# A change to a kernel

A Trainium2 kernel in raw Bass. Each change is traced through the code before it is run; then its result is given, and at the end why.

## The inputs

From the reference program:

~~~python
kernel_name = 'mk_xattn_ffn_d1_seqx_r8_5f9640'
~~~

The reference program's inputs, by name, type and shape:

~~~text
x: float32 [64, 128, 128]
ctx_768: float32 [64, 77, 96]
L0_xattn_W_d2v: float32 [128, 96]
L0_xattn_b_d2v: float32 [128]
L0_xattn_W_img: float32 [128, 128]
L0_xattn_b_img: float32 [128]
L0_xattn_W_txt: float32 [128, 128]
L0_xattn_b_txt: float32 [128]
L0_xattn_W_att0: float32 [64, 128]
L0_xattn_b_att0: float32 [64]
L0_xattn_W_att1: float32 [64, 128]
L0_xattn_b_att1: float32 [64]
L0_xattn_W_f1: float32 [512, 256]
L0_xattn_b_f1: float32 [512]
L0_xattn_W_f2: float32 [128, 512]
L0_xattn_b_f2: float32 [128]
L0_ffn_router_w: float32 [8, 128]
L0_ffn_W1: float32 [8, 128, 512]
L0_ffn_b1: float32 [8, 512]
L0_ffn_W2: float32 [8, 512, 128]
L0_ffn_b2: float32 [8, 128]
~~~

## The kernel

This version passes the check below. Parts that the changes do not touch are left out, as marked.

~~~python
from contextlib import ExitStack
import numpy as np
import concourse.bass as bass
from concourse import mybir
F32 = mybir.dt.float32
BF16 = mybir.dt.bfloat16
I32 = mybir.dt.int32
I16 = mybir.dt.int16
ALU = mybir.AluOpType
ACT = mybir.ActivationFunctionType
AX = mybir.AxisListType.X
P = 128
B = 64
S = 128
E = 128
CT = 77
DC = 96
KV = 64
FF = 512
NC = FF // P
NX = 8
T = B * S
# ... lines 23 to 28 left out
CAP = int(np.ceil(T / NX * 1.25))
TILES = T // P
# ... lines 31 to 35 left out
QUARTER = 4
# ... lines 37 to 39 left out
QC = 4 * CP
NP = 4
PC = B * CT // NP
XP = 8
OWN = (0, 3, 6)
AG = 5
GR = 4
# ... lines 47 to 54 stand in the diff
COUNTS = (E * DC, E * E, E * E, KV * E, KV * E, FF * 2 * E, E * FF)
D2V, IMG, TXT, ATT0, ATT1, F1, F2 = range(7)
NSMALL = 7 + NC + 3
Q_CTX, Q_VIS, Q_IMG, Q_X, Q_CAT, Q_H = range(6)
def wait(eng, sem, value):
    if not isinstance(value, int) or value > 0:
        eng.wait_ge(sem, value)
# ... lines 62 to 65 left out
def for_loop(eng, start, end, body):
    with eng.Fori(start, end) as i:
        body(i)
class Chain:
    def __init__(self, eng, sem):
        self.eng, self.sem, self.base, self.count = eng, sem, 0, 0
    def link(self, ins):
        ins.then_inc(self.sem, 1)
        self.count += 1
    def join(self):
        self.eng.wait_ge(self.sem, self.base + self.count)
    def loop(self, start, end, per, body):
        first = self.base + self.count
        with self.eng.Fori(start, end) as i:
            self.base, self.count = (i - start) * per + first, 0
            body(i)
            assert self.count == per, self.count
        self.base, self.count = first + (end - start) * per, 0
def xattn_moe(nc, x, ctx_in, weights, biases, router_w, W1, b1, W2, b2, out):
    rows = nc.dram_tensor("token_rows", (T, XW), F32).ap()
    with ExitStack() as stack:
        def sb(name, shape, dtype=F32):
            return stack.enter_context(nc.sbuf_tensor(name, shape, dtype))
        def sem(name):
            return stack.enter_context(nc.semaphore(name))
        psum = stack.enter_context(nc.psum_tensor("psum", [P, 8, 512], F32))
        ident = sb("ident", [P, P])
        ident_b = sb("ident_b", [P, P], BF16)
        ones = sb("ones", [P, P])
        ones_b = sb("ones_b", [P, P], BF16)
        not_before_b = sb("not_before_b", [P, P], BF16)
        same_expert = sb("same_expert", [P, P])
# ... lines 98 to 104 stand in the diff
        part_no = sb("part_no", [P, 1])
        rank8 = sb("rank8", [P, NX])
        seg = sb("seg", [P, NX * B])
        wsum = sb("wsum", [P, 7])
        ws = sb("ws", [P, 7])
        wlim = sb("wlim", [P, 2, 7])
        wT = sb("wT", [P, 3 * P], BF16)
# ... lines 112 to 123 left out
        scale = sb("scale", [P, 7])
# ... lines 125 to 127 left out
        big = sb("big", [P, T])
        tok_b = sb("tok_b", [P, T], BF16)
        xqT = sb("xqT", [P, T], BF16)
# ... lines 131 to 144 left out
        ctx_q = tok_b[0:CP, 0:CJ * DC]
# ... lines 146 to 161 left out
        u = [v[:, :].bitcast(F32).rearrange("p (c n) -> p c n", c=NC) for v in (tok_b, xqT)]
# ... lines 163 to 166 left out
        hint = [v[:, 0:G * GT].bitcast(I16).rearrange("p (g c n) -> p g c n", g=G, c=2) for v in (keys, big)]
        hrun = [feat[:, n * GT:(n + 1) * GT].bitcast(I16).rearrange("p (c n) -> p c n", c=2) for n in range(2)]
        def route(n):
            return big[:, n * 512:(n + 1) * 512]
# ... lines 171 to 185 left out
        w1_now = [feat[:, n * FF:(n + 1) * FF] for n in range(DEPTH)]
        b1_now = [sb(f"b1_now{n}", [P, NC]) for n in range(DEPTH)]
        src_of = sb("src_of", [P, TILES], I32)
        expert_of = sb("expert_of", [1, PASSES], I32)
        slot_of = sb("slot_of", [1, PASSES], I32)
        in_pass = sb("in_pass", [P, PASSES])
# ... lines 192 to 204 stand in the diff
        t64 = [sb(f"t64_{n}", [P, B]) for n in range(6)]
        t64i = [sb(f"t64i_{n}", [P, B], I32) for n in range(3)]
        hot_row = xqT[:, :].rearrange("p (t r) -> p t r", t=B)
        hot_tile = feat[:, :].bitcast(BF16)[:, 0:B * 2 * TILES].rearrange("p (t a c) -> p t a c", t=B, a=2)
        hot = qb[:, 0:B * TILES].rearrange("p (t c) -> p t c", t=B)
        s_ctx = [sem(f"ctx_loaded{n}") for n in range(NP)]
# ... lines 211 to 214 left out
        s_const = sem("constants_made")
# ... lines 216 to 283 left out
        s_ltc = sem("logitsT_copied")
        s_rw = sem("router_centred")
        s_lg = sem("logits_ready")
        s_rows = sem("rows_stored")
        s_d = sem("logits_less_max")
        s_ex = sem("logits_exp")
# ... lines 290 to 299 stand in the diff
        s_ht = sem("one_hot_tiles_ready")
        s_hr = sem("one_hot_rows_ready")
        s_hp = sem("tiles_weighted")
        s_inv_mm = sem("one_hots_used")
        s_idx = sem("indices_ready")
        s_g = [sem(f"gathered{n}") for n in range(TURNS)]
# ... lines 306 to 318 left out
        s_dve = sem("vector_chain")
# ... lines 320 to 322 left out
        def bank(n, width=512, rows_=P):
            return psum[0:rows_, n, 0:width]
        def bank_b(n):
            return psum[:, n, :].bitcast(BF16)
        def c4(i):
            return bass.ds(i * GC, GC)
        def g4(i):
            return bass.ds(i * GT, GT)
        def attention_steps(loop, step):
            for t in range(GR - 1):
                step(t, t, t)
            loop(1, G // GR, lambda r: [step(r * GR + (n - 1), (n - 1) % GR, G - 2) for n in range(GR)])
            for t in range(G - 1, G + 3):
                step(t, t % GR, t)
        def hidden_steps(loop, step):
            for t in range(-1, 5):
                step(t, t % 2, t)
            loop(0, (G - 6) // 2, lambda r: [step(r * 2 + (5 + n), (5 + n) % 2, G - 2) for n in range(2)])
# ... lines 341 to 344 left out
        def _(sp):
# ... lines 346 to 366 left out
            for l in range(2):
                for v in ktok[l]:
                    sp.dma_start(v[CT:CT + 1, :].rearrange("p (a k) -> p a k", k=KV),
                                 biases[ATT0 + l].unsqueeze(0).unsqueeze(1).to_broadcast([1, 2 * GB, KV])
# ... lines 371 to 383 left out
        def _(pool):
            pool.memset(ident[:, :], 0.0).then_inc(s_cc, 1)
            pool.memset(ident_b[:, :], 0.0).then_inc(s_cc, 1)
            pool.memset(not_before_b[:, :], 0.0).then_inc(s_cc, 1)
            pool.memset(same_expert[:, :], 0.0).then_inc(s_cc, 1)
            pool.memset(seg[:, :], 1.0).then_inc(s_cc, 1)
            pool.memset(ones[:, :], 1.0).then_inc(s_const, 1)
            pool.memset(ones_b[:, :], 1.0).then_inc(s_const, 1)
            pool.memset(magic[:, :], MAGIC).then_inc(s_const, 1)
            pool.memset(wsum[:, :], 0.0).then_inc(s_const, 1)
            pool.memset(amax[:, :], 0.0).then_inc(s_const, 1)
            pool.memset(rw_wide[:, :], 0.0).then_inc(s_const, 1)
            for k in range(7):
                pool.memset(inv_counts[:, k:k + 1], 1.0 / COUNTS[k]).then_inc(s_const, 1)
            pool.wait_ge(s_cc, 5)
            for m in (ident, ident_b):
                pool.affine_select(out=m[:, :], in_=m[:, :], compare_op=ALU.not_equal, fill=1.0, base=0,
                                   pattern=[[-1, P]], channel_multiplier=1).then_inc(s_const, 1)
            pool.affine_select(out=not_before_b[:, :], in_=not_before_b[:, :], compare_op=ALU.is_gt, fill=-1.0, base=0,
                               pattern=[[1, P]], channel_multiplier=-1).then_inc(s_const, 1)
            for d in range(-(P // NX) + 1, P // NX):
                pool.affine_select(out=same_expert[:, :], in_=same_expert[:, :], compare_op=ALU.not_equal, fill=1.0,
                                   base=NX * d, pattern=[[-1, P]], channel_multiplier=1).then_inc(s_cc, 1)
# ... lines 407 to 418 stand in the diff
                pool.memset(v[:, :], 1.0).then_inc(s_p1, 1)
            pool.iota(pass_no[:, :], pattern=[[1, PASSES]], base=0, channel_multiplier=0,
                      allow_small_or_imprecise_dtypes=True).then_inc(s_const, 1)
            pool.iota(tile_no_b[:, :], pattern=[[1, TILES]], base=0, channel_multiplier=0,
                      allow_small_or_imprecise_dtypes=True).then_inc(s_const, 1)
            pool.iota(row_no_b[:, :], pattern=[[1, P]], base=0, channel_multiplier=0,
                      allow_small_or_imprecise_dtypes=True).then_inc(s_const, 1)
            pool.iota(part_no[:, :], pattern=[[0, 1]], base=0, channel_multiplier=1,
                      allow_small_or_imprecise_dtypes=True).then_inc(s_const, 1)
# ... lines 428 to 431 left out
            for n, new in enumerate(parts[1:]):
                wide = n + 2 <= CT // 11
                dst, old = (so_far, so_far if n else parts[0]) if wide else (
                    avg[:, :], avg[:, :] if n + 2 > CT // 11 + 1 else so_far[:, :, 0])
                pool.tensor_tensor(dst, old, new, ALU.add).then_inc(s_avg, 1)
                pool.wait_ge(s_avg, n + 1)
            def norm(l, i, n):
                pool.wait_ge(s_r[l], i + 1)
                pr = prob[l][n % 2]
                pool.tensor_tensor(pr, pr, arec[:, l, :].unsqueeze(2).to_broadcast([P, GB, CT]), ALU.mult
                                   ).then_inc(s_p[l], 1)
            def residual(i):
                xr = xall[:, bass.ds(i * GB, GB), 0:E]
                pool.tensor_tensor(xr, xr, bf2[:, :].unsqueeze(1).to_broadcast([P, GB, E]), ALU.add).then_inc(s_res, 1)
# ... lines 446 to 458 left out
            def gather(t):
                wait(pool, s_prep, t - RING + NX)
                wait(pool, s_g[t % TURNS], 16 * (t // TURNS))
                pool.indirect_dma_start(xring[:, t % RING, :], None, rows,
                                        bass.IndirectOffsetOnAxis(ap=src_of[:, t:t + 1], axis=0)
                                        ).then_inc(s_g[t % TURNS], 16)
            def scatter(t):
                pool.wait_ge(s_y, t + NX)
                wait(pool, s_o[t % TURNS], 16 * (t // TURNS))
                pool.indirect_dma_start(out_rows, bass.IndirectOffsetOnAxis(ap=src_of[:, t:t + 1], axis=0),
# ... lines 469 to 477 left out
        def _(act):
            def linear(src_bank, dst, k, b):
                return act.activation(dst, src_bank, ACT.Identity, bias=bcol[:, b:b + 1], scale=scale[:, k:k + 1])
# ... lines 481 to 485 left out
            def scale_up(dst, src, k, done):
                act.activation(dst, src, ACT.Identity, bias=magic[0:dst.shape[0], :],
                               scale=inv[0:dst.shape[0], k:k + 1]).then_inc(done, 1)
            act.wait_ge(s_const, 15)
            act.activation(warm[:, :], magic[0:1, :], ACT.Identity, scale=0.0)
# ... lines 491 to 498 left out
            act.copy(attT[:, :, :, :], bank_b(0)[:, 3 * P:4 * P].rearrange("p (l k) -> p l k", l=2)
                     .unsqueeze(2).to_broadcast([P, 2, 2, KV])).then_inc(s_wT, 1)
# ... lines 501 to 516 left out
            act.copy(rw_wide[:, P - NX:P], psum[:, 7, 0:NX]).then_inc(s_rw, 1)
            act.wait_ge(s_var, 1)
            act.activation(tmp[:, 3, :], tmp[:, 2, :], ACT.Sqrt).then_inc(s_std, 1)
            def normalise(n):
                act.wait_ge(s_rs0, 2)
                for t in range(n * XP, (n + 1) * XP):
                    m = act.activation(xn[:, t, :], xall[:, t, 0:E], ACT.Identity, bias=tmp[:, 0, t:t + 1],
                                       scale=xall[:, t, E + 1:E + 2])
# ... lines 525 to 537 left out
            def scale_tokens(k, done):
                act.wait_ge(s_inv, k + 1)
                w = T // XP
                for n in range(XP):
                    if n not in OWN:
                        scale_up(big[:, w * n:w * n + w], big[:, w * n:w * n + w], k, done)
            act.activation(warm[:, :], magic[0:1, :], ACT.Exp, scale=0.0)
            scale_tokens(Q_X, s_xs)
            w = T // XP
# ... lines 547 to 559 left out
            def key_tokens(i, n):
                act.wait_ge(s_kt, i + 1)
                for l in range(2):
                    wait(act, s_av[l], i - (GR - 2) if l else i)
                    v = bank(7, GB * P, CT).rearrange("p (b l k) -> p b l k", b=GB, l=2)[:, :, l:l + 1, :]
                    m = act.activation(ktok[l][n % (GR if l else 2)][0:CT, :].rearrange("p (b a k) -> p b a k", b=GB, a=2),
                                       v.to_broadcast([CT, GB, 2, KV]), ACT.Copy,
                                       scale=scale[0:CT, ATT0 + l:ATT0 + l + 1])
                m.then_inc(s_ktc, 1)
            def exp(l, i, n):
                act.wait_ge(s_sub[l], i + 2)
                pr = prob[l][n % 2]
                act.activation(pr, pr, ACT.Exp, scale=float(E) ** -0.5).then_inc(s_e[l], 1)
# ... lines 573 to 594 left out
            with act.Fori(0, G // 2) as r:
                for n in range(2):
                    for pair in range(2):
                        act.wait_ge(s_h, (r * 2 + n) * 2 + (pair + 1))
                        act.copy(hint[pair][:, bass.ds(r * 2 + n, 1), :, :].rearrange("p g c n -> p (g c) n"),
                                 psum[:, 4 * n + 2 * pair:4 * n + 2 * pair + 2, :]).then_inc(s_hcp, 1)
            act.wait_ge(s_sc, 6)
            def relu(h, c):
                products = hint[c // 2][:, 2 * h:2 * h + 2, c % 2, :]
                act.activation(u[h % 2][:, c, :].rearrange("p (g n) -> p g n", g=2), products, ACT.Relu,
                               bias=h_bias[:, c:c + 1], scale=h_scale[:, :]).then_inc(s_relu, 1)
# ... lines 606 to 621 left out
                if h + 1 < HS:
                    relu(h + 1, 2)
                    relu(h + 1, 3)
                if h >= 1:
                    x1T_out(2 * h - 1)
            act.wait_ge(s_lt, G)
# ... lines 628 to 634 stand in the diff
                               scale=part_no[:, :])
                for q in range(i * HT, (i + 1) * HT, QUARTER):
                    m = act.activation(hot_tile[:, q:q + QUARTER, 1, :], hot[:, q:q + QUARTER, :], ACT.Copy,
                                       scale=float(q // QUARTER))
                m.then_inc(s_hp, 1)
            def gathered_out(a):
# ... lines 641 to 648 left out
            def hidden_out(a):
                act.wait_ge(s_l1, a + 1)
                wait(act, s_l2, a - (DEPTH - 1))
                for c in range(NC):
                    m = act.activation(hT[a % DEPTH][:, P * c:P * c + P], bank(2 + a % 2)[:, P * c:P * c + P],
                                       ACT.Relu, bias=b1_now[a % DEPTH][:, c:c + 1])
# ... lines 655 to 664 left out
        def _(pe):
            pe.sem_inc(s_trc, 2)
            pe.sem_inc(s_mmc, 2)
            def spread_max(k):
                pe.wait_ge(s_amax, k + 1)
                pe.transpose(psum[0:1, 7, 0:P], amax[:, k:k + 1], ident[:, :]).then_inc(s_grow, 1)
                pe.wait_ge(s_gm, k + 1)
                pe.matmul(psum[:, 7, P + k:P + k + 1], ones[0:1, :], gmax[0:1, k:k + 1],
                          start=True, stop=True).then_inc(s_gcol, 1)
            pe.wait_ge(s_const, 15)
            spread_max(Q_CTX)
            pe.wait_ge(s_wsum, 7)
            pe.matmul(bank(6, 7), ones[:, :], wsum[:, :], start=True, stop=True).then_inc(s_wtot, 1)
# ... lines 678 to 703 left out
            pe.transpose(bank(7, NX + NX * NC), small_w[:, :], ident[0:NX + NX * NC, 0:NX + NX * NC]).then_inc(s_wtr, 1)
            def linears(first, w, src, pieces=None):
                for n in range(NQ):
                    pe.wait_ge(s_mmc, first + n + 1)
                    if pieces is not None:
# ... lines 709 to 722 left out
            w = T // XP
            for n in range(XP):
                pe.wait_ge(s_xq, n + 1)
                for j in range(B // XP):
                    m = pe.transpose(bank_b(n)[:, P * j:P * j + P], tok_b[:, w * n + P * j:w * n + P * j + P],
# ... lines 728 to 754 left out
            def turn(l, i, n):
                pe.wait_ge(s_p[l], i + 1)
                pe.wait_ge(s_pt[l], i + 1)
                for b in range(GB):
                    m = pe.transpose(bank(3 + l, 512, CT)[:, P * b:P * b + P], prob[l][n % 2][:, b, :], ident[:, :])
# ... lines 760 to 799 left out
            def hidden(i, c, b):
                pe.matmul(bank(b), f1T[:, 0, P * c:P * c + P], tok_b[:, g4(i)], start=True, stop=False)
                return pe.matmul(bank(b).rearrange("p (b s) -> p b s", b=GB), f1T[:, 1, P * c:P * c + P],
                                 avg_q[:, bass.ds(i * GB, GB)].unsqueeze(2).to_broadcast([P, GB, S]),
# ... lines 804 to 812 left out
            with pe.Fori(0, G // 2) as r:
# ... lines 814 to 825 left out
            def turn_x1(i):
                pe.wait_ge(s_x1, i + 1)
                wait(pe, s_x2c, i - 1)
                for b in range(GB):
                    m = pe.transpose(bank(2 + i % 2)[:, P * b:P * b + P], xall[:, i * GB + b, 0:E], ident[:, :])
# ... lines 831 to 839 left out
                if 1 <= i <= G:
                    turn_x1(i - 1)
                if i >= 2:
                    logits(i - 2)
            pe.wait_ge(s_ltc, 1)
            for b in range(GB):
# ... lines 846 to 868 stand in the diff
                pe.wait_ge(s_hp, i + 1)
                for t in range(i * HT, (i + 1) * HT):
                    pe.matmul(bank(2, 2 * TILES), hot_row[:, t, :], hot_tile[:, t, :, :].rearrange("p a c -> p (a c)"),
                              start=t == 0, stop=t == B - 1)
                    n = t % QUARTER
                    m = pe.matmul(psum[:, 3, n * TILES:(n + 1) * TILES], hot_row[:, t, :], hot[:, t, :],
# ... lines 875 to 880 left out
            def turn_rows(a):
                pe.wait_ge(s_prep, a + 1)
                wait(pe, s_gc, a - 1)
                pe.transpose(bank(a % 2, P), gn[a % DEPTH], ident[:, :]).then_inc(s_gt, 1)
# ... lines 885 to 891 left out
            def layer2(a):
# ... lines 893 to 895 left out
                for c in range(NC):
                    m = pe.matmul(bank(4 + a % 2, E), hT[a % DEPTH][:, P * c:P * c + P],
                                  w2s[:, bass.ds(e, 1), c, :].rearrange("p e d -> p (e d)"),
# ... lines 899 to 910 left out
        def _(dve):
            ch = Chain(dve, s_dve)
            def do(ins):
                ch.link(ins)
                ch.join()
            def global_scale(k, uses, meanwhile=(None, None)):
# ... lines 917 to 919 left out
                dve.tensor_reduce(gmax[0:1, k:k + 1], psum[0:1, 7, 0:P], AX, ALU.max).then_inc(s_gm, 1)
# ... lines 921 to 923 left out
                do(dve.tensor_scalar(iscale[:, k:k + 1], psum[:, 7, P + k:P + k + 1], 1e-8, 1.0 / 127.0,
                                     ALU.max, ALU.mult))
                dve.reciprocal(inv[:, k:k + 1], iscale[:, k:k + 1]).then_inc(s_inv, 1)
                for w in uses:
                    ins = dve.tensor_tensor(scale[:, w:w + 1], ws[:, w:w + 1], iscale[:, k:k + 1], ALU.mult)
                    if w == uses[-1]:
                        ins.then_inc(s_sc, 1)
            def layer_norm_steps(st, mean, n, ready, count, done):
                me, m2e, mo, m2o = (st[:, :, j] for j in (1, 2, 4, 5))
                a, b_, v = tmp[:, 0, 0:n], tmp[:, 1, 0:n], tmp[:, 2, 0:n]
                def sums():
                    dve.wait_ge(ready, count)
                    ch.link(dve.tensor_tensor(a, me, mo, ALU.add))
                    ch.link(dve.tensor_tensor(b_, me, mo, ALU.subtract))
                    ch.link(dve.tensor_tensor(v, m2e, m2o, ALU.add))
                def square():
                    ch.join()
                    dve.tensor_scalar(mean, a, 0.5, None, ALU.mult).then_inc(s_mean, 1)
                    ch.link(dve.tensor_tensor(b_, b_, b_, ALU.mult))
                def combine():
                    ch.join()
                    ch.link(dve.scalar_tensor_tensor(v, b_, float(E) / 4, v, ALU.mult, ALU.add))
                def finish():
                    ch.join()
                    dve.tensor_scalar(v, v, 1.0 / E, EPS, ALU.mult, ALU.add).then_inc(done, 1)
                return sums, square, combine, finish
            w = CJ * DC // NP
            dve.wait_ge(s_const, 13)
            for n in range(NP):
                dve.wait_ge(s_ctx[n], 16)
                ch.link(dve.tensor_reduce(part[0:CP, 0, n:n + 1], ctx_raw[0:CP, w * n:w * n + w], AX, ALU.max,
                                          apply_absolute_value=True))
            ch.join()
            dve.tensor_reduce(amax[0:CP, Q_CTX:Q_CTX + 1], part[0:CP, 0, 0:NP], AX, ALU.max).then_inc(s_amax, 1)
            def weight_sums(which):
                dve.wait_ge(s_w, 16 * 7)
                for k in which:
                    rows_ = KV if k in (ATT0, ATT1) else P
                    dve.tensor_reduce(wsum[0:rows_, k:k + 1], wslice(wraw, k), AX, ALU.add,
                                      apply_absolute_value=True).then_inc(s_wsum, 1)
            def ctx_magic_off(n):
                dve.wait_ge(s_fs, n + 1)
                dve.tensor_scalar(ctx_q[:, w * n:w * n + w], ctx_raw[0:CP, w * n:w * n + w], MAGIC, None, ALU.subtract
# ... lines 967 to 977 left out
            def ternary(which):
                for k in which:
                    rows_ = KV if k in (ATT0, ATT1) else P
# ... lines 981 to 983 left out
                for k in which:
                    rows_ = KV if k in (ATT0, ATT1) else P
                    dve.scalar_tensor_tensor(wslice(wq, k), wslice(wraw, k), wlim[0:rows_, 0, k:k + 1], wslice(wneg, k),
                                             ALU.is_gt, ALU.subtract).then_inc(s_wq, 1)
# ... lines 988 to 994 left out
            dve.tensor_scalar(small_w[0:NX, :], small_w[0:NX, :], rw_mean[:, 1:2], None, ALU.subtract).then_inc(s_rwm, 1)
# ... lines 996 to 1016 left out
            def take_magic_off(dst, first, done, meanwhile=()):
                for n in range(NP):
# ... lines 1019 to 1021 left out
                    dve.tensor_scalar(dst[:, PC * n:PC * n + PC], scaled[:, PC * n:PC * n + PC], MAGIC, None,
                                      ALU.subtract).then_inc(done, 1)
# ... lines 1024 to 1026 left out
            dve.reciprocal(xall[:, :, E + 1], tmp[:, 3, :]).then_inc(s_rs0, 1)
# ... lines 1028 to 1031 left out
            dve.tensor_reduce(amax[:, Q_VIS:Q_VIS + 1], part[:, 0, 0:NP], AX, ALU.max).then_inc(s_amax, 1)
# ... lines 1033 to 1042 left out
            dve.tensor_reduce(amax[:, Q_IMG:Q_IMG + 1], part[:, 0, 0:NP], AX, ALU.max).then_inc(s_amax, 1)
# ... lines 1044 to 1049 left out
            dve.tensor_reduce(amax[:, Q_X:Q_X + 1], part[:, 1, 0:NP], AX, ALU.max).then_inc(s_amax, 1)
            global_scale(Q_X, [TXT], (lambda: take_magic_off(qa, 2 * NP, s_iq), None))
            def quantise_tokens(k, scaled_, done):
                w, waits = T // XP, 0
                for n in range(XP):
# ... lines 1055 to 1061 left out
                    dve.tensor_scalar(tok_b[:, w * n:w * n + w], v, MAGIC, None, ALU.subtract).then_inc(done, 1)
# ... lines 1063 to 1072 left out
            def maximum(l, i):
                dve.wait_ge(s_smm[l], i + 1)
                dve.tensor_reduce(amx[:, l, :], scores_in(l), AX, ALU.max).then_inc(s_mx[l], 1)
            def less_max(l, i, n):
                dve.wait_ge(s_mx[l], i + 1)
                wait(dve, s_t[l], i)
                dve.tensor_tensor(prob[l][n % 2], scores_in(l), amx[:, l, :].unsqueeze(2).to_broadcast([P, GB, CT]),
                                  ALU.subtract).then_inc(s_sub[l], 1)
            def total(l, i, n):
                dve.wait_ge(s_e[l], i + 1)
                dve.tensor_reduce(asum[:, l, :], prob[l][n % 2], AX, ALU.add).then_inc(s_sum[l], 1)
            def invert(l, i):
                dve.wait_ge(s_sum[l], i + 1)
                wait(dve, s_p[l], i)
                dve.reciprocal(arec[:, l, :], asum[:, l, :]).then_inc(s_r[l], 1)
            def update(l, i, n):
                dve.wait_ge(s_av[l], i + 2)
                dst, src = (big[:, g4(i)], fused1[n % GR]) if l else (fused1[n % GR], fused0[n % GR])
                dve.scalar_tensor_tensor(dst, bank(5 + l), 0.1, src, ALU.mult, ALU.add).then_inc(s_up[l], 1)
# ... lines 1092 to 1121 left out
            ch.link(dve.tensor_reduce(part[:, 3, 0:1], avg[:, :], AX, ALU.max, apply_absolute_value=True))
            dve.wait_ge(s_fm, G)
            ch.join()
            do(dve.tensor_reduce(part[:, 3, 1:2], part[:, 2, 0:G], AX, ALU.max))
# ... lines 1126 to 1128 left out
            do(dve.tensor_scalar(avg[:, :], avg[:, :], inv[:, Q_CAT:Q_CAT + 1], MAGIC, ALU.mult, ALU.add))
            dve.tensor_scalar(avg_q[:, :], avg[:, :], MAGIC, None, ALU.subtract).then_inc(s_catq, 1)
            quantise_tokens(Q_CAT, s_cs, s_catq)
            with dve.Fori(0, G) as i:
                for pair in range(2):
# ... lines 1134 to 1136 left out
                    dve.tensor_tensor(hrun[pair], hrun[pair],
                                      hint[pair][:, bass.ds(i, 1), :, :].rearrange("p g c n -> p (g c) n"), ALU.max
                                      ).then_inc(s_hrm, 1)
            dve.wait_ge(s_hrm, 2 * G + 2)
            ch.link(dve.tensor_reduce(part[:, 0, 0:2], hrun[0], AX, ALU.max))
            do(dve.tensor_reduce(part[:, 0, 2:4], hrun[1], AX, ALU.max))
            do(dve.scalar_tensor_tensor(part[:, 1, 0:NC], part[:, 0, 0:NC], scale[:, F1:F1 + 1], bcol[:, 5:5 + NC],
                                        ALU.mult, ALU.add))
            do(dve.tensor_scalar(part[:, 1, 0:NC], part[:, 1, 0:NC], 0.0, None, ALU.max))
            dve.tensor_reduce(amax[:, Q_H:Q_H + 1], part[:, 1, 0:NC], AX, ALU.max).then_inc(s_amax, 1)
            dve.wait_ge(s_grow, Q_H + 1)
            dve.tensor_reduce(gmax[0:1, Q_H:Q_H + 1], psum[0:1, 7, 0:P], AX, ALU.max).then_inc(s_gm, 1)
            dve.wait_ge(s_gcol, Q_H + 1)
            do(dve.tensor_scalar(iscale[:, Q_H:Q_H + 1], psum[:, 7, P + Q_H:P + Q_H + 1], 1e-8, 1.0 / 127.0,
                                 ALU.max, ALU.mult))
            do(dve.reciprocal(inv[:, Q_H:Q_H + 1], iscale[:, Q_H:Q_H + 1]))
            ch.link(dve.tensor_tensor(scale[:, F2:F2 + 1], ws[:, F2:F2 + 1], iscale[:, Q_H:Q_H + 1], ALU.mult))
            ch.link(dve.tensor_scalar(h_bias[:, :], bcol[:, 5:5 + NC], inv[:, Q_H:Q_H + 1], None, ALU.mult))
            ch.join()
            dve.tensor_tensor(h_scale[:, :], scale[:, F1:F1 + 1], inv[:, Q_H:Q_H + 1], ALU.mult).then_inc(s_sc, 1)
            def quantise_hidden(h):
                dve.wait_ge(s_relu, (h + 1) * NC)
                wait(dve, s_f2, 2 * h - 2)
                dve.tensor_scalar(hq[h % 2], u[h % 2], MAGIC, MAGIC, ALU.add, ALU.subtract).then_inc(s_hq, 1)
            def x1(i):
                xr = xall[:, i * GB:(i + 1) * GB, 0:E]
                dve.wait_ge(s_f2, i + 1)
                dve.scalar_tensor_tensor(xr, bank(i % 2).rearrange("p (b d) -> p b d", b=GB), scale[:, F2:F2 + 1],
# ... lines 1165 to 1176 left out
            def inverse_deviation(k):
                dve.wait_ge(s_std2, k + 1)
                dve.wait_ge(s_mean, k + 2)
                dve.reciprocal(xall[:, k * SC:(k + 1) * SC, E + 1], tmp[:, 3, 0:SC]).then_inc(s_rs, 1)
# ... lines 1181 to 1196 left out
            def v3(ap):
                return ap.rearrange("p (t e) -> p t e", e=NX)
            def over_e(ap):
                return ap.unsqueeze(2).to_broadcast([P, B, NX])
            def over_t(ap):
                return ap.unsqueeze(1).to_broadcast([P, B, NX])
            def by_group(ap):
                return ap.rearrange("p (g b) -> p g b", b=GB)
            raw = bank(5).rearrange("p (b g e) -> p g b e", b=GB, e=NX)
            gbe = [P, G, GB, NX]
            dve.wait_ge(s_lg, 1)
            do(dve.tensor_reduce(by_group(t64[1][:, :]), raw, AX, ALU.max))
# ... lines 1209 to 1297 stand in the diff
                                  t64[4][:, t].unsqueeze(2).to_broadcast([P, HT, TILES]), ALU.is_equal
                                  ).then_inc(s_ht, 1)
                dve.tensor_tensor(hot_row[:, t, :], row_no_b[:, :].unsqueeze(1).to_broadcast([P, HT, P]),
                                  t64[5][:, t].unsqueeze(2).to_broadcast([P, HT, P]), ALU.is_equal).then_inc(s_hr, 1)
            for i in range(B // HT):
                one_hots(i)
            def tables():
                first, start, end = spans[:, 0, :], spans[:, 1, :], spans[:, 2, :]
                upto = n8[0][:, :]
# ... lines 1307 to 1310 left out
                do(dve.tensor_scalar(n8i[1][:, :], end, float(P - 1), None, ALU.add))
                ch.link(dve.tensor_scalar(n8i[0][:, :], n8i[0][:, :], 7, None, ALU.arith_shift_right))
                do(dve.tensor_scalar(n8i[1][:, :], n8i[1][:, :], 7, None, ALU.arith_shift_right))
                ch.link(dve.tensor_copy(first, n8i[0][:, :]))
                do(dve.tensor_copy(n8[1][:, :], n8i[1][:, :]))
                do(dve.tensor_tensor(n8[2][:, :], n8[1][:, :], first, ALU.subtract))
                do(dve.tensor_tensor_scan(upto, ones[:, 0:NX], n8[2][:, :], 0.0, ALU.mult, ALU.add))
                do(dve.tensor_tensor(first, n8[1][:, :], upto, ALU.subtract))
                do(dve.tensor_tensor(span_steps[:, :, :], spans[:, :, 1:NX], spans[:, :, 0:NX - 1], ALU.subtract))
# ... lines 1320 to 1323 left out
                do(dve.tensor_tensor(reached_, pass_no[:, :].unsqueeze(2).to_broadcast([P, PASSES, NX - 1]),
                                     upto[:, 0:NX - 1].unsqueeze(1).to_broadcast([P, PASSES, NX - 1]), ALU.is_ge))
                number = big[0:1, 14 * 512:14 * 512 + PASSES]
                ch.link(dve.tensor_reduce(number, reached_[0:1, :, :], AX, ALU.add))
                for k in range(3):
                    ch.link(dve.tensor_tensor(weighted[k], reached_, span_steps[:, k, :].unsqueeze(1)
                                              .to_broadcast([P, PASSES, NX - 1]), ALU.mult))
                ch.join()
                for k in range(3):
                    ch.link(dve.tensor_reduce(span_of[:, k, :], weighted[k], AX, ALU.add))
                ch.join()
                tile_, lo, hi = (span_of[:, k, :] for k in range(3))
                ch.link(dve.tensor_copy(expert_of[:, :], number))
                ch.link(dve.tensor_tensor(n8[3][:, 0:1], part_no[:, :], end[:, 0:1], ALU.subtract))
                do(dve.tensor_tensor(tile_, tile_, pass_no[:, :], ALU.add))
                ch.link(dve.scalar_tensor_tensor(lo, tile_, -float(P), lo, ALU.mult, ALU.add))
                ch.link(dve.scalar_tensor_tensor(hi, tile_, -float(P), hi, ALU.mult, ALU.add))
                do(dve.tensor_scalar(slot_of[:, :], tile_[0:1, :], float(TILES - 1), None, ALU.min))
                ch.link(dve.tensor_scalar(lo, lo, part_no[:, :], None, ALU.is_le))
                do(dve.tensor_scalar(slot_of[:, :], slot_of[:, :], RING - 1, None, ALU.bitwise_and))
                dve.scalar_tensor_tensor(in_pass[:, :], hi, n8[3][:, 0:1], lo, ALU.is_gt, ALU.mult).then_inc(s_idx, 1)
            dve.wait_ge(s_inv_mm, B // HT)
            w = [big[:, (14 + j) * 512:(14 + j) * 512 + TILES] for j in range(2)]
            rest = [psum[:, 3, n * TILES:(n + 1) * TILES] for n in range(QUARTER)]
            ch.link(dve.tensor_copy(w[0], rest[1]))
            ch.join()
            do(dve.scalar_tensor_tensor(w[0], rest[2], 2.0, w[0], ALU.mult, ALU.add))
            do(dve.scalar_tensor_tensor(w[0], rest[3], 3.0, w[0], ALU.mult, ALU.add))
            do(dve.scalar_tensor_tensor(w[1], bank(2)[:, TILES:2 * TILES], float(QUARTER), w[0], ALU.mult, ALU.add))
            dve.scalar_tensor_tensor(src_of[:, :], w[1], float(P), bank(2)[:, 0:TILES], ALU.mult, ALU.add
# ... lines 1354 to 1361 left out
            def prepare(a):
                e, n = where[a]
                m, t = a % DEPTH, min(a, TILES - 1)
                xr = xring[:, bass.ds(n, 1), :].rearrange("p n w -> p (n w)")
                wait(dve, s_l1, a - (DEPTH - 1))
                dve.tensor_copy(w1_now[m], w1s[:, bass.ds(e, 1), :].rearrange("p e f -> p (e f)"))
                wait(dve, s_hc, a - (DEPTH - 1))
                dve.tensor_copy(b1_now[m][:, :], b1col[:, bass.ds(e, 1), :].rearrange("p e c -> p (e c)"))
                dve.wait_ge(s_g[t % TURNS], 16 * (t // TURNS + 1))
                dve.tensor_scalar(gn[m], xr[:, 0:E], xr[:, E:E + 1], xr[:, E + 1:E + 2],
                                  ALU.subtract, ALU.mult).then_inc(s_prep, 1)
            def result(a):
                e, n = where.pop(a)
                dve.wait_ge(s_l2, a + 1)
                dve.tensor_tensor(yt[a % 2], bank(4 + a % 2, E), b2bc[:, bass.ds(e * E, E)], ALU.add).then_inc(s_yt, 1)
# ... lines 1377 to 1379 left out
                y = yring[:, bass.ds(n, 1), :].rearrange("p n e -> p (n e)")
# ... lines 1381 to 1409 left out
~~~

## The check

Each version is built for the chip and then run in the instruction-level simulator with its race detector on. The run must end, and the outputs must be finite and agree with the reference within bounds. A version can fail by a data race, a semaphore race, a deadlock, NaN or inf, wrong values, a read of memory that it has not written, or a refusal by the build. The simulator fills memory that was never written with NaN and refuses most reads of bytes that still belong to an earlier tile.

## Change 1, to the kernel above

~~~diff
--- before.py
+++ after.py
@@ -47,8 +47,11 @@
 XW = E + 2
 MAGIC = 12582912.0
 EPS = 1e-5
-LEVELS = 7
-HALF = 4 ** LEVELS
+FULL = 2.0 ** 26
+WAYS = 8
+LEVELS = 8
+VECTOR_COUNTS = 4
+EXP_IS_ONE = -2.0 ** -25
 HT = 16
 FAR = 32768
 WIDTHS = (DC, E, E, E, E, NC * 2 * E, FF)
@@ -98,7 +101,9 @@
         magic = sb("magic", [P, 1])
         warm = sb("warm", [1, 1])
         inv_counts = sb("inv_counts", [P, 7])
-        steps = sb("steps", [P, LEVELS + 1, 6])
+        nth = sb("nth", [P, WAYS - 1])
+        minus_w = sb("minus_w", [P, LEVELS])
+        enough = sb("enough", [1, WAYS - 1])
         pass_no = sb("pass_no", [P, PASSES])
         tile_no_b = sb("tile_no_b", [P, TILES], BF16)
         row_no_b = sb("row_no_b", [P, P], BF16)
@@ -192,13 +197,14 @@
         spans = sb("spans", [P, 3, NX])
         span_steps = sb("span_steps", [P, 3, NX - 1])
         span_of = sb("span_of", [P, 3, PASSES])
-        cnt = sb("cnt", [P, 3])
-        reached = sb("reached", [P, 3])
+        cnt = sb("cnt", [P, WAYS - 1])
+        reached = sb("reached", [P, WAYS - 1])
+        thr_row = sb("thr_row", [NX, NX])
+        above_row = sb("above_row", [P, NX])
         met = sb("met", [P, 1])
-        base = sb("base", [P, 3])
+        base = sb("base", [P, WAYS - 1])
         thr = sb("thr", [P, 1])
-        half = sb("half", [P, 2])
-        cand = sb("cand", [P, 3])
+        cand = sb("cand", [P, WAYS - 1])
         thr8 = sb("thr8", [P, NX])
         n8 = [sb(f"n8_{n}", [P, NX]) for n in range(4)]
         n8i = [sb(f"n8i_{n}", [P, NX], I32) for n in range(2)]
@@ -290,10 +296,10 @@
         s_v = sem("keys_by_expert")
         s_vt = sem("keys_transposed")
         s_cnt = sem("counts_ready")
+        s_cnt_act = sem("counts_of_scalar_ready")
         s_cnt2 = sem("counts_summed")
+        s_cand = sem("candidates_ready")
         s_thr = sem("threshold_ready")
-        s_thr_r = sem("threshold_row")
-        s_thr_c = sem("threshold_row_copied")
         s_thr_s = sem("threshold_spread")
         s_ms = sem("masks_ready")
         s_ps = sem("prefixes_ready")
@@ -407,12 +413,12 @@
                 pool.wait_ge(s_cc, 5 + d + P // NX)
             segv = seg[:, :].rearrange("p (e t) -> p e t", e=NX)
             pool.memset(segv[:, :, 0:1], 0.0).then_inc(s_const, 1)
-            pool.memset(steps[:, LEVELS, :], 0.0).then_inc(s_const, 1)
             for k in range(LEVELS):
-                w = float(HALF // 4 ** (k + 1))
-                pool.memset(steps[:, k, 0:4], w).then_inc(s_const, 1)
-                for j in (2, 3):
-                    pool.memset(steps[:, k, 2 + j:3 + j], j * w).then_inc(s_const, 1)
+                pool.memset(minus_w[:, k:k + 1], -FULL / WAYS ** (k + 1)).then_inc(s_const, 1)
+            pool.memset(enough[:, 0:4], float(-CAP)).then_inc(s_const, 1)
+            pool.memset(enough[:, 4:WAYS - 1], float(T - 2 * CAP)).then_inc(s_const, 1)
+            pool.iota(nth[:, :], pattern=[[1, WAYS - 1]], base=1, channel_multiplier=0,
+                      allow_small_or_imprecise_dtypes=True).then_inc(s_const, 1)
             for e in range(NX):
                 pool.memset(rank8[:, e:e + 1], float(NX - e)).then_inc(s_const, 1)
             for v in probT:
@@ -628,7 +634,15 @@
             act.copy(route(9), bank(4)).then_inc(s_ltc, 1)
             sqrt2(B // SC - 1)
             act.wait_ge(s_d, 1)
-            act.activation(route(0), route(0), ACT.Exp).then_inc(s_ex, 1)
+            act.activation(route(4), route(0), ACT.Exp).then_inc(s_ex, 1)
+            act.wait_ge(s_vt, 2)
+            for k in range(LEVELS):
+                if k:
+                    act.wait_ge(s_cand, k)
+                for j in range(VECTOR_COUNTS, WAYS - 1):
+                    m = act.activation(route(5 + j), bank(3), ACT.Sign, bias=cand[:, j:j + 1], scale=-1.0,
+                                       accum_out=cnt[:, j:j + 1])
+                m.then_inc(s_cnt_act, 1)
             for i in range(B // HT):
                 act.wait_ge(s_ht, i + 1)
                 act.activation(hot_tile[:, i * HT:(i + 1) * HT, 0, :], hot[:, i * HT:(i + 1) * HT, :], ACT.Copy,
@@ -846,23 +860,32 @@
                 m = pe.transpose(bank(5)[:, P * b:P * b + P], route(9)[:, P * b:P * b + P], ident[:, :])
             m.then_inc(s_lg, 1)
             pe.wait_ge(s_v, 1)
-            for n in range(4):
-                m = pe.transpose(bank(0)[:, P * n:P * n + P], route(2)[:, P * n:P * n + P], ident[:, :])
-            m.then_inc(s_vt, 1)
-            with pe.Fori(0, 2 * LEVELS) as k:
+            for dst in (bank(0), bank(3)):
+                for n in range(4):
+                    m = pe.transpose(dst[:, P * n:P * n + P], route(2)[:, P * n:P * n + P], ident[:, :])
+                m.then_inc(s_vt, 1)
+            def count_up(k, n):
+                pe.matmul(bank(1 + k % 2, n), ones[0:1, :], enough[:, 0:n], start=True, stop=False)
                 pe.wait_ge(s_cnt, k + 1)
-                pe.matmul(bank(1, 3), same_expert[:, :], cnt[:, :], start=True, stop=True).then_inc(s_cnt2, 1)
+                if k < LEVELS:
+                    pe.wait_ge(s_cnt_act, k + 1)
+                pe.matmul(bank(1 + k % 2, n), same_expert[:, :], cnt[:, 0:n], start=False, stop=True
+                          ).then_inc(s_cnt2, 1)
+            for k in range(LEVELS):
+                count_up(k, WAYS - 1)
+            count_up(LEVELS, 4)
             pe.wait_ge(s_thr, 1)
-            pe.transpose(psum[0:1, 2, 0:P], thr[:, :], ident[:, :]).then_inc(s_thr_r, 1)
-            pe.wait_ge(s_thr_c, 1)
-            pe.matmul(bank(3, NX), ones[0:1, :], t64[0][0:1, 0:NX], start=True, stop=True).then_inc(s_thr_s, 1)
-            above, ties, final = (tok_b[:, n * 512:(n + 1) * 512] for n in range(3))
+            pe.matmul(bank(4, NX), ones[0:NX, :], thr_row[:, :], start=True, stop=True).then_inc(s_thr_s, 1)
+            ties, final = tok_b[:, 0:512], tok_b[:, 512:1024]
+            pe.wait_ge(s_thr, 2)
             pe.wait_ge(s_ms, 1)
-            pe.matmul(bank(4), ones_b[:, :], above, start=True, stop=True)
-            pe.matmul(bank(5), ones_b[:, :], ties, start=True, stop=True)
+            by_tile = bank(5).rearrange("p (e t) -> p t e", e=NX)
+            pe.matmul(by_tile, ones_b[:, :], ties.rearrange("p (t e) -> p t e", e=NX), start=True, stop=False)
+            pe.matmul(by_tile[:, 0, :], ones[:, :], above_row[:, :], start=False, stop=True)
             pe.matmul(bank(6), not_before_b[:, :], ties, start=True, stop=True).then_inc(s_ps, 1)
             pe.wait_ge(s_ms, 2)
-            pe.matmul(bank(0), ones_b[:, :], final, start=True, stop=True)
+            pe.matmul(bank(0).rearrange("p (e t) -> p t e", e=NX), ones_b[:, :],
+                      final.rearrange("p (t e) -> p t e", e=NX), start=True, stop=True)
             pe.matmul(bank(1), not_before_b[:, :], final, start=True, stop=True).then_inc(s_ps, 1)
             def place(i):
                 pe.wait_ge(s_hr, i + 1)
@@ -1209,89 +1232,85 @@
             do(dve.tensor_tensor(route(0).rearrange("p (g b e) -> p g b e", b=GB, e=NX), raw,
                                  by_group(t64[1][:, :]).unsqueeze(3).to_broadcast(gbe), ALU.subtract))
             dve.tensor_tensor(v3(route(0)), v3(route(0)), over_e(xall[:, :, E + 1]), ALU.mult).then_inc(s_d, 1)
+            dve.wait_ge(s_d, 1)
+            do(dve.scalar_tensor_tensor(v3(route(1)), v3(route(0)), EXP_IS_ONE, over_t(rank8[:, :]), ALU.is_ge, ALU.mult))
+            do(dve.tensor_reduce(t64[2][:, :], v3(route(1)), AX, ALU.max))
+            ch.link(dve.tensor_tensor(v3(route(1)), v3(route(1)), over_e(t64[2][:, :]), ALU.is_equal))
+            ch.link(dve.memset(thr[:, :], 0.0))
+            ch.link(dve.tensor_scalar(cand[:, :], nth[:, :], -FULL / WAYS, None, ALU.mult))
             dve.wait_ge(s_ex, 1)
-            do(dve.tensor_reduce(t64[1][:, :], v3(route(0)), AX, ALU.add))
-            do(dve.reciprocal(t64[2][:, :], t64[1][:, :]))
-            do(dve.tensor_tensor(v3(route(0)), v3(route(0)), over_e(t64[2][:, :]), ALU.mult))
+            do(dve.tensor_reduce(t64[1][:, :], v3(route(4)), AX, ALU.add))
             top = t64[3][:, :]
-            do(dve.tensor_reduce(top, v3(route(0)), AX, ALU.max))
-            do(dve.tensor_tensor(v3(route(0)), v3(route(0)), over_e(top), ALU.is_equal))
-            do(dve.tensor_tensor(v3(route(0)), v3(route(0)), over_t(rank8[:, :]), ALU.mult))
-            do(dve.tensor_reduce(t64[2][:, :], v3(route(0)), AX, ALU.max))
-            do(dve.tensor_tensor(v3(route(1)), v3(route(0)), over_e(t64[2][:, :]), ALU.is_equal))
-            dve.tensor_tensor(v3(route(2)), v3(route(1)), over_e(top), ALU.mult).then_inc(s_v, 1)
+            do(dve.reciprocal(top, t64[1][:, :]))
+            dve.scalar_tensor_tensor(v3(route(2)), over_e(top), -FULL, v3(route(1)), ALU.mult, ALU.mult
+                                     ).then_inc(s_v, 1)
             dve.wait_ge(s_vt, 1)
-            key = route(3)
-            digits = route(8).bitcast(I16)[:, 0:512]
-            ch.link(dve.tensor_copy(key, bank(0)))
-            do(dve.tensor_scalar(route(4), bank(0), float(HALF), MAGIC, ALU.mult, ALU.add))
-            do(dve.tensor_scalar(route(4), route(4), MAGIC, None, ALU.subtract))
-            do(dve.scalar_tensor_tensor(route(5), key, float(HALF), route(4), ALU.mult, ALU.is_lt))
-            do(dve.tensor_tensor(digits, route(4), route(5), ALU.subtract))
-            def level(k, done):
-                for j in range(3):
-                    m = dve.tensor_scalar(route(4 + j).bitcast(I16)[:, 0:512], digits, cand[:, j:j + 1], None,
-                                          ALU.is_ge, ALU.add, accum_out=cnt[:, j:j + 1])
+            key = bank(0)
+            def count(column, limit, form):
+                return dve.tensor_scalar(route(5 + column).bitcast(I16)[:, 0:512], key, limit, None, form, ALU.add,
+                                         accum_out=cnt[:, column:column + 1])
+            def level(k):
+                w = FULL / WAYS ** (k + 1)
+                for j in range(VECTOR_COUNTS):
+                    m = count(j, cand[:, j:j + 1], ALU.is_le)
                 m.then_inc(s_cnt, 1)
-                w = steps[:, bass.ds(k, 1), 0:3].rearrange("p a b -> p (a b)")
-                below = steps[:, bass.ds(k + 1, 1), 3:6].rearrange("p a b -> p (a b)")
-                ch.link(dve.tensor_scalar(base[:, :], below, thr[:, :], None, ALU.add))
-                dve.wait_ge(s_cnt2, done)
-                do(dve.tensor_scalar(reached[:, :], bank(1, 3), float(CAP), None, ALU.is_ge, ALU.add,
+                if k + 1 < LEVELS:
+                    do(dve.tensor_scalar(base[:, :], nth[:, :], -w / WAYS, thr[:, :], ALU.mult, ALU.add))
+                dve.wait_ge(s_cnt2, k + 1)
+                do(dve.tensor_scalar(reached[:, :], bank(1 + k % 2, WAYS - 1), 0.0, None, ALU.is_ge, ALU.add,
                                      accum_out=met[:, :]))
-                ch.link(dve.scalar_tensor_tensor(cand[:, :], w, met[:, :], base[:, :], ALU.mult, ALU.add))
-                do(dve.scalar_tensor_tensor(thr[:, :], w[:, 0:1], met[:, :], thr[:, :], ALU.mult, ALU.add))
-            def search(n):
-                ch.link(dve.memset(thr[:, :], 0.0))
-                do(dve.tensor_copy(cand[:, :], steps[:, 0, 3:6]))
-                level(0, n * LEVELS + 1)
-                ch.loop(0, (LEVELS - 1) // 3, 4 * 3,
-                        lambda r: [level(r * 3 + k, r * 3 + (k + n * LEVELS + 1)) for k in (1, 2, 3)])
-                do(dve.tensor_scalar(half[:, n:n + 1], thr[:, :], 1.0 / HALF, None, ALU.mult))
-            search(0)
-            do(dve.tensor_scalar(route(4), key, half[:, 0:1], float(HALF) ** 2, ALU.subtract, ALU.mult))
-            do(dve.tensor_scalar(digits, route(4), -1.0, float(HALF), ALU.max, ALU.min))
-            search(1)
-            dve.scalar_tensor_tensor(thr[:, :], half[:, 1:2], 1.0 / HALF, half[:, 0:1], ALU.mult, ALU.add
-                                     ).then_inc(s_thr, 1)
-            dve.wait_ge(s_thr_r, 1)
-            dve.tensor_copy(t64[0][0:1, 0:NX], psum[0:1, 2, 0:NX]).then_inc(s_thr_c, 1)
+                if k + 1 < LEVELS:
+                    dve.scalar_tensor_tensor(cand[:, :], minus_w[:, k:k + 1].to_broadcast([P, WAYS - 1]), met[:, :],
+                                             base[:, :], ALU.mult, ALU.add).then_inc(s_cand, 1)
+                    ch.link(dve.scalar_tensor_tensor(thr[:, :], met[:, :], -w, thr[:, :], ALU.mult, ALU.add))
+                    dve.wait_ge(s_cand, k + 1)
+                else:
+                    do(dve.scalar_tensor_tensor(thr[:, :], met[:, :], -w, thr[:, :], ALU.mult, ALU.add))
+            for k in range(LEVELS):
+                level(k)
+            do(dve.tensor_scalar(cand[:, 0:4], nth[:, 0:4], -1.0, thr[:, :], ALU.mult, ALU.add))
+            for j in range(4):
+                m = count(j, cand[:, j:j + 1], ALU.is_le)
+            m.then_inc(s_cnt, 1)
+            dve.wait_ge(s_cnt2, LEVELS + 1)
+            do(dve.tensor_scalar(reached[:, 0:4], bank(1 + LEVELS % 2, 4), 0.0, None, ALU.is_ge, ALU.add,
+                                 accum_out=met[:, :]))
+            do(dve.scalar_tensor_tensor(thr[:, :], met[:, :], -1.0, thr[:, :], ALU.mult, ALU.add))
+            dve.tensor_scalar(thr_row[:, :], ident[0:NX, 0:NX], thr[0:NX, :], None, ALU.mult).then_inc(s_thr, 1)
+            do(count(0, thr[:, :], ALU.is_lt))
+            dve.tensor_scalar(above_row[:, :], same_expert[:, 0:NX], cnt[:, 0:1], None, ALU.mult).then_inc(s_thr, 1)
             dve.wait_ge(s_thr_s, 1)
-            do(dve.tensor_copy(thr8[:, :], bank(3, NX)))
-            above, ties, final = (tok_b[:, n * 512:(n + 1) * 512] for n in range(3))
+            do(dve.tensor_scalar(thr8[:, :], bank(4, NX), -1.0 / FULL, 1e-30, ALU.mult, ALU.max))
+            mine, ties, final = route(1), tok_b[:, 0:512], tok_b[:, 512:1024]
+            limit, tie, above, keep = (t64[n][:, :] for n in (1, 2, 4, 5))
             def et(ap):
                 return ap.rearrange("p (e t) -> p t e", e=NX)
-            ch.link(dve.tensor_tensor(et(above), v3(route(2)), over_t(thr8[:, :]), ALU.is_gt))
-            do(dve.tensor_tensor(v3(route(0)), v3(route(2)), over_t(thr8[:, :]), ALU.is_equal))
-            dve.tensor_tensor(et(ties), v3(route(0)), v3(route(1)), ALU.mult).then_inc(s_ms, 1)
-            def earlier(columns, rows_, full):
-                do(dve.tensor_tensor_scan(full, seg[:, :], columns, 0.0, ALU.mult, ALU.add))
-                do(dve.tensor_tensor(v3(route(7)), et(full), et(rows_), ALU.add))
+            def own(rank_, of):
+                do(dve.tensor_tensor(rank_, rank_, mine if of is None else of, ALU.mult))
+                do(dve.tensor_reduce(t64[1][:, :], v3(rank_), AX, ALU.add))
+            do(dve.tensor_tensor(v3(route(4)), v3(mine), over_t(thr8[:, :]), ALU.mult))
+            do(dve.tensor_reduce(limit, v3(route(4)), AX, ALU.add))
+            ch.link(dve.scalar_tensor_tensor(above, top, 1.0, limit, ALU.min, ALU.is_gt))
+            do(dve.scalar_tensor_tensor(tie, top, 1.0, limit, ALU.min, ALU.is_equal))
+            dve.tensor_tensor(v3(ties), v3(mine), over_e(tie), ALU.mult).then_inc(s_ms, 1)
             dve.wait_ge(s_ps, 1)
-            do(dve.tensor_reduce(n8[0][:, :], bank(4).rearrange("p (e t) -> p e t", e=NX), AX, ALU.add))
-            do(dve.tensor_scalar(n8[1][:, :], n8[0][:, :], -1.0, float(CAP), ALU.mult, ALU.add))
-            earlier(bank(5), bank(6), route(6))
-            do(dve.tensor_tensor(v3(route(7)), v3(route(7)), over_t(n8[1][:, :]), ALU.is_lt))
-            do(dve.tensor_tensor(v3(route(7)), v3(route(7)), et(ties), ALU.mult))
-            do(dve.tensor_tensor(v3(route(7)), v3(route(7)), et(above), ALU.add))
-            do(dve.tensor_reduce(t64[1][:, :], v3(route(7)), AX, ALU.add))
-            do(dve.tensor_scalar(t64[1][:, :], t64[1][:, :], -1.0, 1.0, ALU.mult, ALU.add))
-            do(dve.tensor_tensor(v3(route(7))[:, :, 0], v3(route(7))[:, :, 0], t64[1][:, :], ALU.add))
-            do(dve.tensor_copy(route(8), route(7)))
-            dve.tensor_copy(et(final), v3(route(7))).then_inc(s_ms, 1)
+            do(dve.tensor_tensor_scan(route(6), seg[:, :], bank(5), 0.0, ALU.mult, ALU.add))
+            do(dve.tensor_tensor(v3(route(4)), et(route(6)), v3(bank(6)), ALU.add))
+            own(route(4), None)
+            do(dve.scalar_tensor_tensor(keep, t64[1][:, :], float(CAP), tie, ALU.is_lt, ALU.mult))
+            do(dve.tensor_tensor(keep, keep, above, ALU.add))
+            ch.link(dve.tensor_tensor(v3(final), v3(mine), over_e(keep), ALU.mult))
+            do(dve.tensor_scalar(tie, keep, -1.0, 1.0, ALU.mult, ALU.add))
+            dve.tensor_tensor(v3(final)[:, :, 0], v3(final)[:, :, 0], tie, ALU.add).then_inc(s_ms, 1)
             dve.wait_ge(s_ps, 2)
             ends = route(6).rearrange("p (e t) -> p e t", e=NX)[:, :, B - 1]
             do(dve.tensor_tensor_scan(route(6), ones[:, 0:1].to_broadcast([P, 512]), bank(0), 0.0, ALU.mult, ALU.add))
-            do(dve.tensor_tensor(v3(route(7)), et(route(6)), et(bank(1)), ALU.add))
-            do(dve.tensor_tensor(route(7), route(7), route(8), ALU.mult))
-            do(dve.tensor_reduce(t64[1][:, :], v3(route(7)), AX, ALU.add))
-            do(dve.tensor_copy(t64i[0][:, :], t64[1][:, :]))
-            ch.link(dve.tensor_scalar(t64i[1][:, :], t64i[0][:, :], 7, None, ALU.arith_shift_right))
-            ch.link(dve.tensor_scalar(t64i[2][:, :], t64i[0][:, :], P - 1, None, ALU.bitwise_and))
-            ch.join()
-            ch.link(dve.tensor_copy(t64[4][:, :], t64i[1][:, :]))
-            ch.link(dve.tensor_copy(t64[5][:, :], t64i[2][:, :]))
-            ch.join()
+            do(dve.tensor_tensor(v3(route(7)), et(route(6)), v3(bank(1)), ALU.add))
+            own(route(7), final)
+            position = t64[1][:, :]
+            do(dve.tensor_scalar(t64[2][:, :], position, 0.5 - P / 2, 1.0 / P, ALU.add, ALU.mult))
+            do(dve.tensor_scalar(t64[4][:, :], t64[2][:, :], MAGIC, MAGIC, ALU.add, ALU.subtract))
+            do(dve.scalar_tensor_tensor(t64[5][:, :], t64[4][:, :], -float(P), position, ALU.mult, ALU.add))
             def one_hots(i):
                 t = slice(i * HT, (i + 1) * HT)
                 dve.tensor_tensor(hot[:, t, :], tile_no_b[:, :].unsqueeze(1).to_broadcast([P, HT, TILES]),
~~~

### Trace

1. The diff, hunk by hunk.
- Constants: `FULL`, `WAYS=8`, `LEVELS=8`, `VECTOR_COUNTS=4`, `EXP_IS_ONE`.
- Buffers: `steps` and `half` go; `nth`, `minus_w`, `enough`, `thr_row`, `above_row` come; `cnt`, `reached`, `base`, `cand` are [P,7].
- Semaphores: `s_cnt_act`, `s_cand` come; `s_thr_r`, `s_thr_c` go.
- Pool: constant fills on `s_const`.
- Scalar: exp into route(4), then Sign counts of bank 3 into `cnt[:,4:7]`, scratch route(9..11).
- PE: keys into banks 0 and 3; `count_up` in banks 1 and 2; threshold spread in bank 4; prefixes in banks 5, 6, 0, 1.
- Vector: new search, selection and positions.

2. Constants. `minus_w` gives 8 increments, `enough` 2, `nth` 1, in place of 1+7·3=22. The visible total goes from 51 to 40. The printed waits ask 13 and 15, reached before this block (6+7+2=15). A later wait on `s_const` would stand in omitted lines, so nothing is decided from it. `enough` holds -1280 in columns 0..3 and 8192-2560=5632 in columns 4..6, all seven written. `nth` is 1..7.

3. Key arithmetic. `top` is 1/sum, about 1/8 to 1, so `-FULL*top` has magnitude 2^23 to 2^26 and is an integer. Level widths run 2^23, 2^20, down to 4 at k=7. Candidates at multiples of 4 are exact in fp32. The final candidates thr+1..thr+4 (in magnitude) may round, but a rounded one lands on thr, thr+2 or thr+4, and adding `met` rounds the same way. The search stays exact.

4. Does Sign count ties wrongly? It sums gt-lt = 2gt+eq-8192; adding 5632 tests 2gt+eq ≥ 2560. A candidate equal to the wanted key can be missed when gt+eq ≥ 1280. Then thr settles 4 below it, and the closing four candidates on Vector, which use `is_le`, reach it with `met`=4. The missed tie is recovered there.

5. Scalar against Vector on `cand` and `cnt`. At k=0 `cand` is linked and joined before `s_v`; PE waits `s_v`, Scalar waits `s_vt` ≥ 2. At k=1 Scalar waits `s_cand` ≥ 1. Vector rewrites `cand` only after `s_cnt2` ≥ k+1, which PE increments after `s_cnt_act` ≥ k+1. The last trip, k=7, adds no `s_cand`; Scalar's last wait asks 7. Scratch route(9) was read by the bank 5 transposes, which PE issued before those that raise `s_vt`. Both directions are closed.

6. PE banks. `count_up(2)` writes `enough` into bank 1 before its `s_cnt` ≥ 3. Could Vector still read bank 1 from level 0? PE has passed `s_cnt` ≥ 2 at k=1, and Vector raised that after the joined `reached` of level 0. The same holds at k=7 for bank 2 and at k=8 for bank 1. Scalar reads bank 3, Vector bank 0, PE writes 1 or 2: no shared bank. Each accumulation starts with `start=True` and adds once in its own bank, so the zero region that the Trainium skill describes for a first matmul clears no other open group.

7. Tail. `thr_row` is a diagonal of thr over 8 partitions; K=8 with `ones[0:NX,:]` spreads it. `above_row` adds the count above at tile 0 of each expert in bank 5, and the scan with `seg` carries it through that expert's 64 columns. Bank 6 and `final` both use (t e) order, matching `v3`. `limit` in t64[1] is consumed before `own` overwrites it. Position 0 gives -63.5/128, rounding to 0; position 127 gives 63.5/128, also 0; 128 gives 64.5/128, rounding to 1. Values agree. An expert below capacity leaves thr at 0, and the 1e-30 floor keeps all its tokens above.

8. Vector against itself. `do` is `ch.link(ins)` then `ch.join()`, so the wait comes after the instruction, never before it. Before `s_v`, route(1), thr and cand are linked and `do(reduce)` after `s_ex` joins them; later readers follow that join. `met` and `reached` come through `do`. These hold.

9. Who orders `thr` in the levels? Level 0 ends with `cand ... then_inc(s_cand, 1)`, then `ch.link(... thr[:, :] ...)`, then `dve.wait_ge(s_cand, k + 1)`. The wait is satisfied by the instruction before the `thr` write and says nothing of it. Level 1 issues four counts, which read `cand`, then `do(dve.tensor_scalar(base, nth, -w/WAYS, thr, ...))`, which reads `thr` as a pointer scalar. Its join on `s_dve` follows the read, and the wait on `s_cnt2` is later still.

10. Does another wait cover it? `s_cnt` from level 1's counts goes to PE, and Vector learns of it only through `s_cnt2` ≥ 2, after `base`. At levels 1 to 6 no wait lies between the write and the read. At level 7 there is no `base`, and the in-place `thr` update comes after `s_cnt2` ≥ 8, which covers the earlier write. The removed code used `do` on `thr`, which joined it before the next level.

11. Is queue order enough? The Trainium skill's VectorE page says the drain does not make a same-engine read-after-write safe, and that a semaphore or one intervening op removed the measured staleness. Four counts intervene, so silicon would probably return the right bytes. The check asks for ordering, however, and the kernel puts a wait even after its own `s_d` on Vector before rereading route(0). Four intervening instructions are timing, not a recorded order.

12. Weighing. Values, banks, cross-engine handshakes and the tie case all close. The one open pair is the `thr` write at the end of levels 0 to 5 and its read for `base` in the next level, with no semaphore between. It occurs on every run, first at level 1. The forecast is a reported data race on `thr`; the remaining doubt is whether the detector accepts the in-order Vector queue with four instructions between.

Verdict before the run: it fails with a data race (chance of passing: 36 in 100).

### Result

The version failed with a data race.

~~~text
RaceCondition: Single-core race (core 0)
READ(thr) without proper synchronization with prior op WRITE(thr) which is DVE instruction #552, but this READ is only synchronized with DVE instructions through #551.
Prior Instruction I-8290 : DVE TensorScalarPtr out=[dt.float32@thr_set:[[1, 128], [1, 1]]] in=[dt.float32@met_set:[[1, 128], [1, 1]], -8388608, dt.float32@thr_set:[[1, 128], [1, 1]]] op0=AluOpType.mult reverse0=False op1=AluOpType.add reverse1=False apply_transpose=False is_tensor_scalar_addr=False is_scalar_tensor_tensor=True is_tensor_tensor_scan=False negate_second_output=False  update:S[vector_chain]++1
Current Instruction I-8296 : DVE TensorScalarPtr out=[dt.float32@base_set:[[7, 128], [1, 7]]] in=[dt.float32@nth_set:[[7, 128], [1, 7]], -131072, dt.float32@thr_set:[[1, 128], [1, 1]]] op0=AluOpType.mult reverse0=False op1=AluOpType.add reverse1=False apply_transpose=False is_tensor_scalar_addr=False is_scalar_tensor_tensor=False is_tensor_tensor_scan=False negate_second_output=False  update:S[vector_chain]++1
~~~

## Trying a fix

Steps 9 and 10 found this. WRITE #552, scale -8388608 = -2^23, is level 0's linked `thr` update; the READ, scale -131072 = -2^20/8, is level 1's `base`. `s_cand` covers only through #551, the `cand` write. A join before `base` supplies the missing order and leaves the counts ahead of it.

~~~diff
--- before.py
+++ after.py
@@ -1256,4 +1256,5 @@
                 m.then_inc(s_cnt, 1)
                 if k + 1 < LEVELS:
+                    ch.join()
                     do(dve.tensor_scalar(base[:, :], nth[:, :], -w / WAYS, thr[:, :], ALU.mult, ALU.add))
                 dve.wait_ge(s_cnt2, k + 1)
~~~

The join waits for every linked increment, the `thr` update included, before `base` reads it at levels 1 to 6. Level 7 is covered by `s_cnt2` and the join after `reached`. The join adds no increment and waits only for issued work, so no count shifts and no deadlock arises. The other printed rereads have a join or handshake. What remains is a fault further on, in the tail or in a left-out wait on `s_const`, whose total changed. Chance of passing: 85 in 100.

The patched version passed the check.

The run confirms that the named race is gone and that no second fault hid behind it in this check; the patched version was not run on a chip. The patch cures the fault: `ch.join()` makes `base` wait for the `thr` write. At level 0 the join adds nothing needed. Writing the `thr` update with `do` would have served too.

## Why change 1 failed

The deciding rule is that on Vector a same-engine read after a write needs a wait or an explicit drain between them; the message shows that order missing, and the Trainium skill's VectorE page says that the DRAIN after each op does not make such a read safe. Before the change the level closed with `do` on `thr`, so its own join protected the next read. With four counts between, a chip would likely read the right value (not run), since that page measured no stale read once one operation intervened; that is an observation about timing, not an order, and the check asks for the order.

The trace in hindsight. The forecast was right. Steps 9 and 10 decided it. Where step 10 says that no wait lies between the write and the read, and step 12 that no semaphore does, this holds only of waits that cover the write: the wait on `s_cand` that step 9 quotes does stand there, and counts only the instruction before. Recounted: the constant fills go from 22 to 11 and the visible total from 51 to 40; widths run from 2^23 down to 4; the Sign test is 2gt+eq ≥ 2560; `base` is formed at levels 0 to 6, so the open writes are those of levels 0 to 5. Step 2 left any later `s_const` wait to omitted lines; the failure does not depend on one, and the patched version ran to its end. The doubt in step 12 is settled: the detector does not accept queue order with four instructions between. The trace named no second fault, and the run of the patched version showed none.

To carry over. When a same-engine chain on Vector is reordered so that a wait on one result's own semaphore replaces a join, check which instruction the wait counts: a write issued after that instruction stays open until an explicit drain or a wait that covers it, such as a join or a handshake that a later instruction of the same engine starts, and a wait placed after its reader comes too late.
